# A change to a kernel

A Trainium2 kernel in Tile for eight cores. Each change is traced through the code before it is run; then its result is given, and at the end why.

## The inputs

From the reference program:

~~~python
kernel_name = 'mk_macaron_d1_jaxref_r8_598669'
~~~

The reference program's inputs, by name, type and shape, before any split over the cores:

~~~text
L0_attn_inputs: bfloat16 [4, 1024, 128]
L0_attn_nu_log: bfloat16 [128]
L0_attn_theta_log: bfloat16 [128]
L0_attn_B_re: bfloat16 [128, 128]
L0_attn_B_im: bfloat16 [128, 128]
L0_attn_C_re: bfloat16 [128, 128]
L0_attn_C_im: bfloat16 [128, 128]
L0_attn_D: bfloat16 [128]
L0_attn_gamma_log: bfloat16 [128]
L0_ffn_router_w: bfloat16 [8, 128]
L0_ffn_router_b: bfloat16 [8]
L0_ffn_w1: bfloat16 [8, 1024, 128]
L0_ffn_b1: bfloat16 [8, 1024]
L0_ffn_w2: bfloat16 [8, 128, 512]
L0_ffn_b2: bfloat16 [8, 128]
~~~

## The kernel

This version passes the check below.

~~~python
import contextlib
import math
import concourse.bass as bass
from concourse import mybir
F32 = mybir.dt.float32
F16 = mybir.dt.float16
BF16 = mybir.dt.bfloat16
ACT = mybir.ActivationFunctionType
OP = mybir.AluOpType
AX = mybir.AxisListType
ET = mybir.EngineType
P = 128
Q = P - 1
E = 8
NB = 4
GROUPS = [list(range(8))]
MAGIC = 12582912.0
TRANSPOSES = ((1, (0,)), (1, (1,)), (2, (0, 1)), (1, (2, 3)), (1, (4, 5)), (2, (2, 3, 4, 5)), (1, (6, 7)), (2, (6, 7)))
POOL_TINY = 142
WARM = 10
URGENT = {-40: 0.75, -39: 0.75, -38: 0.75, -37: 0.25, -80: 1}
BOUNCE = ("r3", "R0", "R1")
AHEAD = {"DVE": 100, "ACT": 300, "POOL": 600, "PE": 100}
XD = ("r0", "r1", "r2", "R0", "R1", "R3")
NORM_V = ("r0", "r1", "r2", "l0", "l1", "l2", "l3", "R0", "R1")
OFF1, OFF2 = (0, 2, 4, 6), (0, 1, 3, 5)
FINE = {"P2OFFm0": 2.1, "PRm3": -2, "YLEADM1": 0.1, "YLEADM3": 0.6, "YLEADM2": 1.1, "P2OFFM2": 0.1}
GRAIN = 1
YLEAD, P2OFF, RPR, STEP1, STEP2 = 2, 0.3, -12, 8, 6
SLOTS = {"p1": 2, "p2": 2, "y": 1, "m": 3, "sl": 8, "hh": 6, "p2s": 2}
def bc(ap, d, n):
    ap = ap.unsqueeze(d)
    shape = list(ap.shape)
    shape[d] = n
    return ap.broadcast_to(shape)
def input_shard_spec():
    return {"L0_attn_inputs": (None, ("core_a", "core_b", "hbm"), None)}
class Plan:
    CROSS = 200
    LAT = {
        ("ACT", "DVE"): 152, ("ACT", "POOL"): 180, ("ACT", "PE"): 300, ("ACT", "ACT"): 135,
        ("DVE", "ACT"): 200, ("DVE", "POOL"): 155, ("DVE", "PE"): 285, ("DVE", "DVE"): 127,
        ("POOL", "ACT"): 110, ("POOL", "DVE"): 110, ("POOL", "PE"): 215, ("POOL", "POOL"): 106,
        ("PE", "PE"): 0,
    }
    def __init__(self):
        self.tasks, self.writers, self.at = [], {}, {}
        self.alloc, self.users, self.free = {}, {}, {}
    def add(self, opts, r=(), w=(), pr=0, ps=None):
        k = len(self.tasks)
        self.tasks.append((opts, tuple(r), tuple(w), pr, ps))
        for key in w:
            self.writers.setdefault(key, []).append(k)
        for key in set(r) | set(w):
            self.users.setdefault(key, []).append(k)
    def place(self):
        n = len(self.tasks)
        deps = []
        for k, (opts, r, w, pr, ps) in enumerate(self.tasks):
            d = set()
            for key in r:
                ws = self.writers.get(key, [])
                assert ws or key in self.at, key
                d.update(ws)
            for key in w:
                d.update(j for j in self.writers[key] if j < k)
            deps.append(d - {k})
        start, done, eng_of = {}, {}, {}
        free = dict(self.free)
        holders = {tag: [None] * c for tag, c in SLOTS.items()}
        todo = set(range(n))
        users_left = {}
        order = []
        def slot_time(tag):
            best = None
            for h in holders[tag]:
                if h is None:
                    return 0
                us = self.users[h]
                if all(u in done for u in us):
                    t = max(done[u] for u in us) + (300 if tag in ("p1", "p2", "y", "m") else self.CROSS)
                    best = t if best is None else min(best, t)
            return best
        while any(self.tasks[k][3] < 900 for k in todo):
            best = None
            for k in todo:
                opts, r, w, pr, ps = self.tasks[k]
                if pr >= 900 and free.get("PE", 0) > 9000:
                    continue
                if any(j not in done for j in deps[k]):
                    continue
                st = 0
                if ps is not None:
                    st = slot_time(ps[1])
                    if st is None:
                        continue
                base = max([st] + [self.at[key] for key in r if key in self.at])
                for o, (eng, cost, fn) in enumerate(opts):
                    t = base
                    for j in deps[k]:
                        t = max(t, done[j] + self.LAT.get((eng_of[j], eng), self.CROSS))
                    t = max(t, free.get(eng, 0))
                    c = ((t - AHEAD.get(eng, 0) * URGENT.get(pr, 0)) // GRAIN, pr, o, k, t)
                    if best is None or c < best:
                        best = c
            assert best is not None, [self.tasks[k][1:4] for k in sorted(todo)][:5]
            _, pr, o, k, t = best
            opts, r, w, _, ps = self.tasks[k]
            eng, cost, fn = opts[o]
            if callable(cost):
                cost = cost(t)
            if ps is not None:
                key, tag = ps[0], ps[1]
                hs = holders[tag]
                pick = None
                for i, h in enumerate(hs):
                    tt = 0 if h is None else (max(done[u] for u in self.users[h]) if all(u in done for u in self.users[h]) else None)
                    if tt is not None and (pick is None or tt < pick[0]):
                        pick = (tt, i)
                hs[pick[1]] = key
            start[k], done[k], eng_of[k] = t, t + cost, eng
            free[eng] = t + cost
            todo.discard(k)
            order.append((t, len(order), k, o))
        self.order = sorted(order)
        return max(done.values())
def kernel(tc, ins, outs):
    nc = tc.nc
    out = outs[0]
    x_in = ins["L0_attn_inputs"]
    v, s, g, pe, sp = nc.vector, nc.scalar, nc.gpsimd, nc.tensor, nc.sync
    with contextlib.ExitStack() as st_:
        en = st_.enter_context
        const = en(tc.sbuf_pool(name="const", bufs=1))
        pools = {
            "sl": en(tc.sbuf_pool(name="psl", bufs=SLOTS["sl"])),
            "p2s": en(tc.sbuf_pool(name="pp2s", bufs=SLOTS["p2s"])),
            "hh": en(tc.sbuf_pool(name="phh", bufs=SLOTS["hh"])),
        }
        for tag in ("p1", "p2", "y", "m"):
            pools[tag] = en(tc.psum_pool(name="ps_" + tag, bufs=SLOTS[tag]))
        en(tc.manual_schedule(engines={ET.Pool, ET.SP, ET.PE, ET.Activation, ET.DVE}))
        pl_ = Plan()
        tl = {}
        def sb(key, shape, dt):
            tl[key] = const.tile(shape, dt, name=key.replace(".", "_"))
            return tl[key]
        def pe_cost(cols, n=1):
            return lambda t: cols / (1.2 if t < 4700 else 1.95) + n
        def act_cost(n, ptr=False, sbuf=False):
            return (93 if sbuf else 50) + n / 1.2 + (94 if ptr else 0)
        def dve(n, rate=0.96, extra=0):
            return 65 + n / rate + extra
        def add(eng, cost, fn, r=(), w=(), pr=0, ps=None):
            pl_.add([(eng, cost, fn)], r, w, pr, ps)
        s.preload_act_table(ACT.Exp)
        xb = sb("xb", [P, NB, P], BF16)
        xs = x_in[:, :, :].rearrange("b p d -> p b d")
        sp.dma_start(out=xb[:, 0:1], in_=xs[:, 0:1])
        rwn = sb("rwn", [E, P], BF16)
        vec = sb("vec", [P, 4], BF16)
        for i, k in enumerate(("nu_log", "theta_log", "gamma_log")):
            s.dma_start(out=vec[:, i : i + 1], in_=ins["L0_attn_" + k][:].unsqueeze(1))
        s.dma_start(out=rwn[:], in_=ins["L0_ffn_router_w"][:, :])
        rb = sb("rb", [E, 1], BF16)
        b2n = sb("b2n", [P, P], BF16)
        lrn = sb("lrn", [P, 4, P], BF16)
        pl_.at["x0"], pl_.at["rwn"], pl_.at["vec"] = 2200, 3800, 3400
        for i in range(1, NB):
            pl_.at[f"x{i}"] = 4500
        w1T, w2T = {}, {}
        when = 4500
        for k, es in TRANSPOSES:
            n = len(es)
            if k == 1:
                t = sb(f"w1T{es[0]}", [P, 1, n * 1024], BF16)
                sp.dma_start_transpose(out=t[:], in_=ins["L0_ffn_w1"][es[0] : es[0] + n].rearrange("e h d -> (e h) d"))
            else:
                t = sb(f"w2T{es[0]}", [P, 4, n * P], BF16)
                sp.dma_start_transpose(out=t[:], in_=ins["L0_ffn_w2"][es[0] : es[0] + n].rearrange("e d h -> (e d) h"))
            for i, e in enumerate(es):
                if k == 1:
                    w1T[e] = t[:, 0, i * 1024 : (i + 1) * 1024]
                else:
                    w2T[e] = t[:, :, i * P : (i + 1) * P]
                pl_.at[f"w{k}T{e}"] = when
            size = n * (2 if k == 1 else 1)
            if k == 1 and es[0] == 0:
                sp.dma_start(out=xb[:, 1:4], in_=xs[:, 1:4])
                when += 100
            when += 1180 if size <= 2 else 2004
        pl_.at["loaded"] = when + 500
        pl_.free["SP"] = when - 1500
        w1f = sb("w1f", [P, E, 1024], F16)
        ident = sb("ident", [P, P], F32)
        cmat = sb("cmat", [P, P], BF16)
        x1t = sb("x1t", [P, 2, NB, P], F16)
        NI = P + 8
        io = sb("io", [P, NI], F32)
        nhalf = sb("nhalf", [P, 2], F32)
        identb = sb("identb", [P, P], BF16)
        ident16 = sb("ident16", [P, P], F16)
        sel = sb("sel", [P, E, P], F16)
        rwf = sb("rwf", [E, P], F32)
        rwT = sb("rwT", [P, E], F32)
        def pool_dma(key, fn, pr):
            add("POOL", 531, fn, w=[key + "'"], pr=pr)
            add("DMA" + key, 2000, lambda: None, r=[key + "'"], w=[key], pr=pr)
        add("POOL", 135, lambda: g.memset(ident[:], 1.0), w=["id0"], pr=-100)
        add("POOL", 238, lambda: g.affine_select(out=ident[:], in_=ident[:], pattern=[[-1, P]], compare_op=OP.is_equal, fill=0.0, base=0, channel_multiplier=1), r=["id0"], w=["ident"], pr=-99)
        pool_dma("rb", lambda: g.dma_start(out=rb[:], in_=ins["L0_ffn_router_b"][:].unsqueeze(1)), -97)
        pool_dma("b1row", lambda: g.dma_start(out=w1f[Q:P], in_=ins["L0_ffn_b1"][:, :].unsqueeze(0)), -96)
        add("POOL", 238, lambda: g.affine_select(out=cmat[:], in_=ident[:], pattern=[[0, P]], compare_op=OP.not_equal, fill=-1.0, base=-Q, channel_multiplier=1), r=["ident"], w=["cmat"], pr=-98.5)
        def iotas():
            g.iota(io[:, :P], pattern=[[1, P]], base=0, channel_multiplier=0, allow_small_or_imprecise_dtypes=True)
            g.iota(io[:, P:], pattern=[[-128, 8]], base=128 * 7, channel_multiplier=0, allow_small_or_imprecise_dtypes=True)
        zpad = sb("zpad", [P, 5, P], F16)
        add("POOL", 570, lambda: g.memset(zpad[:], 0.0), w=["evz"], pr=-88)
        add("POOL", 260, iotas, w=["io"], pr=-94)
        add("POOL", 135, lambda: g.memset(b2n[:], 0.0), w=["b2z"], pr=-93.5)
        pool_dma("b2n", lambda: g.dma_start(out=b2n[:E], in_=ins["L0_ffn_b2"][:, :]), -93)
        pl_.tasks[-2] = pl_.tasks[-2][:1] + (("b2z",),) + pl_.tasks[-2][2:]
        evt = sb("evt", [P, NB, P], F16)
        add("POOL", 455, lambda: g.memset(evt[:], 0.0), w=["evz2"], pr=-45)
        add("POOL", 455, lambda: g.memset(x1t[:, 1], 1.0), w=["x1s1"], pr=-70)
        pool_dma("D", lambda: g.dma_start(out=vec[:, 3:4], in_=ins["L0_attn_D"][:].unsqueeze(1)), -72)
        for i, k in enumerate(("B_re", "B_im", "C_re", "C_im")):
            pool_dma("lrn" + str(i), lambda i=i, k=k: g.dma_start(out=lrn[:, i], in_=ins["L0_attn_" + k][:, :]), -71)
        add("DVE", 70, lambda: v.memset(nhalf[:], -0.5), w=["nhalf"], pr=-100)
        epst = sb("epst", [P, 1], F32)
        add("DVE", 70, lambda: v.memset(epst[:], 1e-5), w=["epst"], pr=-100)
        x32s = sb("x32s", [P, 3, P], F32)
        add("DVE", 470, lambda: v.memset(x32s[:], 1.0), w=["x32s"], pr=-98)
        add("DVE", 541, lambda: v.memset(x1t[:, 0], 1.0), w=["x1s0"], pr=-99)
        add("DVE", 135, lambda: v.tensor_copy(out=identb[:], in_=ident[:]), r=["ident"], w=["identb"], pr=-60)
        add("DVE", 135, lambda: v.tensor_copy(out=ident16[:], in_=ident[:]), r=["ident"], w=["ident16"], pr=-85)
        add("ACT", 947, lambda: s.activation(out=sel[:], in_=ident[:, :E].unsqueeze(2).broadcast_to([P, E, P]), func=ACT.Copy), r=["ident"], w=["sel"], pr=-99)
        add("DVE", 135, lambda: v.tensor_scalar(out=rwf[:], in0=rwn[:], scalar1=0.5, scalar2=None, op0=OP.mult), r=["rwn"], w=["rwf0"], pr=-90)
        add("DVE", 135, lambda: v.tensor_scalar(out=rwf[:, :Q], in0=rwf[:, :Q], scalar1=rwf[:, Q:], scalar2=None, op0=OP.subtract), r=["rwf0"], w=["rwf1"], pr=-90)
        add("DVE", 70, lambda: v.tensor_scalar(out=rwf[:, Q:], in0=rb[:], scalar1=0.5, scalar2=None, op0=OP.mult), r=["rb", "rwf1"], w=["rwf"], pr=-90)
        def new(key, tag, shape, dt):
            tl[key] = pools[tag].tile(shape, dt, name=tag, tag=tag)
            return tl[key]
        def prw():
            pe.transpose(new("prw", "m", [P, E], F32)[:], rwf[:], ident[:E, :E])
        add("PE", 60, prw, r=["rwf", "ident"], w=["prw"], pr=-90, ps=("prw", "m"))
        add("DVE", 73, lambda: v.tensor_copy(out=rwT[:], in_=tl["prw"][:]), r=["prw"], w=["rwT"], pr=-90)
        warm = sb("warm", [P, 512], BF16)
        add("DVE", 141, lambda: v.memset(warm[:], 0.0), w=["warm"], pr=-101)
        def warm_up():
            t = new("wps", "m", [P, 512], F32)
            for _ in range(9):
                pe.matmul(t[:], lhsT=warm[:, :P], rhs=warm[:], start=True, stop=True)
        add("PE", 9 * 428, warm_up, r=["warm"], w=["wps"], pr=-200, ps=("wps", "m"))
        for i in range(WARM):
            key = f"wps{i}"
            add("PE", pe_cost(512), lambda key=key: pe.matmul(new(key, "m", [P, 512], F32)[:], lhsT=warm[:, :P], rhs=warm[:], start=True, stop=True), r=["warm", "wps"], w=[key], pr=900 + i, ps=(key, "m"))
        ex = sb("ex", [P, 3], F32)
        nnu = sb("nnu", [P, 2], F32)
        th = sb("th", [P, 1], F32)
        r0 = sb("r0", [P, 2, P], F32)
        r1 = sb("r1", [P, P], F32)
        wm = sb("wm", [P, 7], F32)
        ang = sb("ang", [P, 2, NI], F32)
        rnd = sb("rnd", [P, 2, NI], F32)
        trig = sb("trig", [P, 2, NI], F32)
        trg = sb("trg", [P, 2, P], F16)
        tr16 = sb("tr16", [P, 2, P], F16)
        wtab = sb("wtab", [P, 2, 16, 2], F32)
        wc = sb("wc", [P, 2, E, 2], F32)
        t16 = sb("t16", [P, 2, P], F16)
        lrT = sb("lrT", [P, 6, P], BF16)
        dD = sb("dD", [P, P], F16)
        df = sb("df", [P, 1], F32)
        TP = -92
        add("ACT", 96, lambda: s.activation(out=ex[:], in_=vec[:, 0:3], func=ACT.Exp), r=["vec"], w=["ex"], pr=TP)
        def nnus():
            v.tensor_scalar(out=nnu[:, 0:1], in0=ex[:, 0:1], scalar1=-1.0, scalar2=None, op0=OP.mult)
            v.tensor_scalar(out=nnu[:, 1:2], in0=ex[:, 0:1], scalar1=128.0, scalar2=None, op0=OP.mult)
            v.tensor_scalar(out=th[:], in0=ex[:, 1:2], scalar1=1.0 / (2 * math.pi), scalar2=None, op0=OP.mult)
        add("DVE", 210, nnus, r=["ex"], w=["nnu"], pr=TP)
        def exps():
            s.activation(out=r1[:], in_=io[:, :P], func=ACT.Exp, bias=nnu[:, 0:1], scale=nnu[:, 0:1])
            s.activation(out=wm[:], in_=io[:, P : P + 7], func=ACT.Exp, bias=nnu[:, 1:2], scale=nnu[:, 0:1])
            s.preload_act_table_set("silu_and_others")
        add("ACT", 387 + 286 + 1283, exps, r=["nnu", "io"], w=["exps"], pr=TP)
        LP = -50
        add("POOL", 594, lambda: g.tensor_scalar(out=ang[:, 0], in0=io[:], scalar1=th[:], scalar2=None, op0=OP.mult), r=["nnu", "io"], w=["ang0"], pr=LP)
        add("POOL", 512, lambda: g.tensor_scalar(out=ang[:, 1], in0=ang[:, 0], scalar1=0.25, scalar2=None, op0=OP.add), r=["ang0"], w=["ang1"], pr=LP)
        add("POOL", 1079, lambda: g.tensor_scalar(out=rnd[:], in0=ang[:], scalar1=MAGIC, scalar2=MAGIC, op0=OP.add, op1=OP.subtract), r=["ang1"], w=["rnd"], pr=LP)
        add("POOL", 712, lambda: g.tensor_tensor(out=ang[:], in0=ang[:], in1=rnd[:], op=OP.subtract), r=["rnd"], w=["ang2"], pr=LP)
        add("ACT", 320, lambda: s.activation(out=trig[:], in_=ang[:], func=ACT.Sin, scale=6.283184), r=["ang2", "exps"], w=["trig"], pr=LP)
        add("POOL", 241, lambda: g.memset(r0[:], 0.0), w=["r0z"], pr=LP)
        add("POOL", 335, lambda: g.tensor_copy(out=r0[:, :, 1:], in_=r1[:, 0:1].unsqueeze(1).broadcast_to([P, 2, P - 1])), r=["r0z", "exps"], w=["r0"], pr=LP)
        add("POOL", 894, lambda: g.tensor_scalar(out=trg[:], in0=trig[:, :, :P], scalar1=ex[:, 2:3], scalar2=None, op0=OP.mult), r=["trig"], w=["trg"], pr=LP)
        add("POOL", 336, lambda: g.tensor_copy(out=tr16[:], in_=trig[:, :, :P]), r=["trig"], w=["tr16"], pr=LP)
        add("POOL", 55, lambda: g.memset(wtab[:], 0.0), w=["wtz"], pr=LP)
        def wtabs():
            for a in range(2):
                g.tensor_tensor(out=wtab[:, a, :7, a], in0=trig[:, 1, P : P + 7], in1=wm[:], op=OP.mult)
            g.tensor_tensor(out=wtab[:, 1, :7, 0], in0=trig[:, 0, P : P + 7], in1=wm[:], op=OP.mult)
            g.tensor_scalar(out=wtab[:, 0, :7, 1], in0=wtab[:, 1, :7, 0], scalar1=-1.0, scalar2=None, op0=OP.mult)
        add("POOL", 765, wtabs, r=["trig", "wtz"], w=["wtab"], pr=LP)
        add("POOL", 600, lambda: g.tensor_tensor(out=t16[:], in0=trig[:, :, :P], in1=bc(r1[:], 1, 2), op=OP.mult), r=["trig", "exps"], w=["t16"], pr=LP)
        add("POOL", 124, lambda: g.tensor_copy(out=df[:], in_=vec[:, 3:4]), r=["D"], w=["df"], pr=LP)
        add("POOL", 574, lambda: g.tensor_scalar(out=dD[:], in0=ident[:], scalar1=df[:], scalar2=None, op0=OP.mult), r=["df", "ident"], w=["dD"], pr=LP)
        pid = v.partition_id()
        add("DVE", 77, lambda: v.tensor_copy(out=wc[:], in_=wtab[:, :, bass.ds(7 - pid, E), :]), r=["wtab"], w=["wc"], pr=LP)
        def plr():
            t = new("plr", "m", [P, 4, P], BF16)
            for i in range(4):
                pe.transpose(t[:, i], lrn[:, i], identb[:])
        add("PE", pe_cost(512, 4), plr, r=["lrn0", "lrn1", "lrn2", "lrn3", "identb"], w=["plr"], pr=LP, ps=("plr", "m"))
        pl_.add([("ACT", 478, lambda: s.activation(out=lrT[:, 0:4], in_=tl["plr"][:], func=ACT.Copy)), ("DVE", 598, lambda: v.tensor_copy(out=lrT[:, 0:4], in_=tl["plr"][:]))], r=["plr"], w=["lrT"], pr=LP)
        add("POOL", 812, lambda: g.tensor_scalar(out=lrT[:, 4:6], in0=lrT[:, 2:4], scalar1=-1.0, scalar2=None, op0=OP.mult), r=["lrT"], w=["lrN"], pr=LP)
        def prep(e):
            for h in range(2):
                hs = slice(h * 512, h * 512 + 512)
                key, tag = f"pf{e}.{h}", f"p{h + 1}"
                def mm(key=key, tag=tag, hs=hs):
                    pe.matmul(new(key, tag, [P, 512], F32)[:], lhsT=cmat[:], rhs=w1T[e][:, hs], start=True, stop=True)
                add("PE", pe_cost(512), mm, r=[f"w1T{e}", "cmat"], w=[key], pr=e - 1.5, ps=(key, tag))
                pl_.add(
                    [
                        ("ACT", 478, lambda key=key, hs=hs: s.activation(out=w1f[:Q, e, hs], in_=tl[key][:Q], func=ACT.Copy)),
                        ("DVE", 598, lambda key=key, hs=hs: v.tensor_copy(out=w1f[:Q, e, hs], in_=tl[key][:Q])),
                    ],
                    r=[key],
                    w=[f"w1f{e}.{h}"],
                    pr=e - 1.5,
                )
        def layernorm(n, src, skey, pr, dt=F32):
            st, mv = sb(n + ".st", [P, 6], F32), sb(n + ".mv", [P, 2], F32)
            ve, rs, nm, xn = sb(n + ".ve", [P, 1], F32), sb(n + ".rs", [P, 1], F32), sb(n + ".nm", [P, 1], F32), sb(n + ".xn", [P, P], dt)
            add("DVE", 202, lambda: v.bn_stats(out=st[:], in_=src()), r=[skey], w=[n + ".st"], pr=pr)
            add("DVE", 75, lambda: v.bn_aggr(out=mv[:], in_=st[:]), r=[n + ".st"], w=[n + ".mv"], pr=pr)
            add("POOL", POOL_TINY, lambda: g.tensor_tensor(out=ve[:], in0=mv[:, 1:2], in1=epst[:], op=OP.add), r=[n + ".mv", "epst"], w=[n + ".ve"], pr=pr)
            add("POOL", 505, lambda: g.tensor_tensor(out=rs[:], in0=ve[:], in1=nhalf[:, 0:1], op=OP.pow), r=[n + ".ve", "nhalf"], w=[n + ".rs"], pr=pr)
            if n not in NORM_V:
                add("POOL", 233, lambda: g.tensor_scalar(out=nm[:], in0=mv[:, 0:1], scalar1=rs[:], scalar2=-1.0, op0=OP.mult, op1=OP.mult), r=[n + ".rs"], w=[n + ".nm"], pr=pr)
                add("ACT", 387, lambda: s.activation(out=xn[:], in_=src(), func=ACT.Identity, scale=rs[:], bias=nm[:]), r=[n + ".nm", skey, "exps"], w=[n + ".xn"], pr=pr)
            else:
                add("DVE", 256, lambda: v.tensor_scalar(out=xn[:], in0=src(), scalar1=mv[:, 0:1], scalar2=rs[:], op0=OP.subtract, op1=OP.mult), r=[n + ".rs", skey], w=[n + ".xn"], pr=pr)
            idt, ikey = (ident, "ident") if dt == F32 else (ident16, "ident16")
            add("PE", pe_cost(256 if dt == F32 else 128), lambda: pe.transpose(new(n + ".pt", "m", [P, P], dt)[:], xn[:], idt[:]), r=[n + ".xn", ikey], w=[n + ".pt"], pr=pr, ps=(n + ".pt", "m"))
        def route(n, src, skey, x1_, x1key, pr):
            layernorm(n, src, skey, pr)
            x32 = x32s[:, (int(n[1]) + (n[0] == "R")) % 3]
            mx, sm = sb(n + ".mx", [P, 8], F32), sb(n + ".sm", [P, 1], F32)
            tn = sb(n + ".tn", [P, E], F32)
            gts = zpad[:, (int(n[1]) + (n[0] == "R")) % 3]
            gt = gts[:, :E]
            g16, xg = sb(n + ".g16", [P, P], F16), sb(n + ".xg", [P, E, P], F16)
            add("ACT", 158, lambda: s.activation(out=x32[:Q], in_=tl[n + ".pt"][:Q], func=ACT.Copy), r=[n + ".pt", "x32s"], w=[n + ".x32"], pr=pr)
            add("ACT", 158, lambda: s.activation(out=x1_[:Q], in_=tl[n + ".pt"][:Q], func=ACT.Copy), r=[n + ".pt", x1key], w=[n + ".x1"], pr=pr + 0.01)
            mk = sb(n + ".mk", [P, E], F32)
            def ml():
                pe.matmul(new(n + ".pl", "m", [P, E], F32)[:], lhsT=x32, rhs=rwT[:], start=True, stop=True)
            add("PE", 60, ml, r=[n + ".x32", "rwT"], w=[n + ".pl"], pr=pr, ps=(n + ".pl", "m"))
            add("DVE", 77, lambda: v.max(out=mx[:], in_=tl[n + ".pl"][:]), r=[n + ".pl"], w=[n + ".mx"], pr=pr)
            add("DVE", 130, lambda: v.tensor_scalar(out=sm[:], in0=mx[:, 0:1], scalar1=mx[:, 1:2], scalar2=-1.0, op0=OP.add, op1=OP.mult), r=[n + ".mx"], w=[n + ".sm"], pr=pr)
            add("ACT", 160, lambda: s.activation(out=tn[:], in_=tl[n + ".pl"][:], func=ACT.Tanh, scale=2.0, bias=sm[:]), r=[n + ".sm", n + ".pl", "exps"], w=[n + ".t0"], pr=pr)
            add("DVE", 138, lambda: v.tensor_scalar(out=mk[:], in0=tl[n + ".pl"][:], scalar1=mx[:, 1:2], scalar2=None, op0=OP.is_ge), r=[n + ".mx", n + ".pl"], w=[n + ".mk"], pr=pr + 0.01)
            add("DVE", 77, lambda: v.scalar_tensor_tensor(out=gt, in0=tn[:], scalar=1.0, in1=mk[:], op0=OP.add, op1=OP.mult), r=[n + ".t0", n + ".mk", "evz"], w=[n + ".gt"], pr=pr)
            add("PE", pe_cost(128), lambda: pe.transpose(new(n + ".pg", "m", [P, P], F16)[:], gts, ident16[:]), r=[n + ".gt", "ident16"], w=[n + ".pg"], pr=pr, ps=(n + ".pg", "m"))
            pl_.add([("ACT", 158, lambda: s.activation(out=g16[:], in_=tl[n + ".pg"][:], func=ACT.Copy, scale=0.5)), ("DVE", 198, lambda: v.tensor_scalar(out=g16[:], in0=tl[n + ".pg"][:], scalar1=0.5, scalar2=None, op0=OP.mult))], r=[n + ".pg"], w=[n + ".g16"], pr=pr)
            if n in BOUNCE:
                gd, gb = nc.dram_tensor(n + "gd", (E, P), F16, kind="Internal"), sb(n + ".gb", [P, E, P], F16)
                add("SP", 450, lambda: sp.dma_start(out=gd[:, :], in_=g16[:E]), r=[n + ".g16"], w=[n + ".gq"], pr=pr)
                add("NETa" + n, 2000, lambda: None, r=[n + ".gq"], w=[n + ".gd"], pr=pr)
                add("SP", 450, lambda: sp.dma_start(out=gb[:], in_=bc(gd[:, :], 0, P)), r=[n + ".gd"], w=[n + ".gr"], pr=pr)
                add("NETb" + n, 2200, lambda: None, r=[n + ".gr"], w=[n + ".gb"], pr=pr)
                for e0 in range(0, E, 4):
                    add(
                        "DVE",
                        332,
                        lambda e0=e0: v.tensor_tensor(out=xg[:, e0 : e0 + 4], in0=gb[:, e0 : e0 + 4], in1=bc(x1_, 1, 4), op=OP.mult),
                        r=[n + ".gb", n + ".x1"],
                        w=[n + f".xg{e0}"],
                        pr=pr + 0.02,
                    )
                return
            for e0 in range(0, E, 4):
                key = n + f".pb{e0}"
                def mm(e0=e0, key=key):
                    t = new(key, "m", [P, 4, P], F32)
                    for j in range(4):
                        pe.matmul(t[:, j], lhsT=sel[:, e0 + j], rhs=g16[:], start=True, stop=True)
                add("PE", pe_cost(512, 4), mm, r=[n + ".g16", "sel"], w=[key], pr=pr + 0.02, ps=(key, "m"))
                if n in XD:
                    add(
                        "DVE",
                        602,
                        lambda e0=e0, key=key: v.tensor_tensor(out=xg[:, e0 : e0 + 4], in0=tl[key][:], in1=bc(x1_, 1, 4), op=OP.mult),
                        r=[key, n + ".x1"],
                        w=[n + f".xg{e0}"],
                        pr=pr + 0.02,
                    )
                    continue
                gb = sb(n + f".gb{e0}", [P, 4, P], F16)
                add("ACT", 478, lambda key=key, gb=gb: s.activation(out=gb[:], in_=tl[key][:], func=ACT.Copy), r=[key], w=[n + f".gb{e0}"], pr=pr + 0.02)
                add(
                    "DVE",
                    332,
                    lambda e0=e0, gb=gb: v.tensor_tensor(out=xg[:, e0 : e0 + 4], in0=gb[:], in1=bc(x1_, 1, 4), op=OP.mult),
                    r=[n + f".gb{e0}", n + ".x1"],
                    w=[n + f".xg{e0}"],
                    pr=pr + 0.02,
                )
        def moe(n, rn, x1_, pr):
            for e in range(E):
                u = f"{n}.{e}"
                def m1(e=e, u=u):
                    t = new(u + ".p1", "p1", [P, 4, P], F32)
                    for j in range(4):
                        pe.matmul(t[:, j], lhsT=w1f[:, e, j * P : (j + 1) * P], rhs=x1_, start=True, stop=True)
                def m2(e=e, u=u):
                    t = new(u + ".p2", "p2", [P, 4, P], F32)
                    for j in range(4):
                        pe.matmul(t[:, j], lhsT=w1f[:, e, 512 + j * P : 512 + (j + 1) * P], rhs=tl[rn + ".xg"][:, e], start=True, stop=True)
                def my(e=e, u=u):
                    if e == 0:
                        y = new(n + ".y", "y", [P, P], F32)
                        pe.matmul(y[:], lhsT=tl[rn + ".g16"][:], rhs=b2n[:], start=True, stop=False)
                    y, hh = tl[n + ".y"], tl[u + ".hh"]
                    for j in range(4):
                        pe.matmul(y[:], lhsT=hh[:, j], rhs=w2T[e][:, j], start=False, stop=e == E - 1 and j == 3)
                q = pr + e + FINE.get("PR" + n, 0)
                add("PE", pe_cost(512, 4), m1, r=[f"w1f{e}.0", "b1row", rn + ".x1"], w=[u + ".p1"], pr=q, ps=(u + ".p1", "p1"))
                add("PE", pe_cost(512, 4), m2, r=[f"w1f{e}.1", "b1row", rn + f".xg{e // 4 * 4}"], w=[u + ".p2"], pr=q + FINE.get("P2OFF" + n, P2OFF), ps=(u + ".p2", "p2"))
                add("ACT", 478, lambda u=u: s.activation(out=new(u + ".sl", "sl", [P, 4, P], F16)[:], in_=tl[u + ".p1"][:], func=ACT.Silu), r=[u + ".p1", "exps"], w=[u + ".sl"], pr=q, ps=(u + ".sl", "sl"))
                if n != "m0" and e in (OFF1 if n[0] == "m" else OFF2):
                    add("ACT", 478, lambda u=u: s.activation(out=new(u + ".p2s", "p2s", [P, 4, P], F16)[:], in_=tl[u + ".p2"][:], func=ACT.Copy), r=[u + ".p2"], w=[u + ".p2s"], pr=q, ps=(u + ".p2s", "p2s"))
                    add(
                        "POOL",
                        1107,
                        lambda u=u: g.tensor_tensor(out=new(u + ".hh", "hh", [P, 4, P], F16)[:], in0=tl[u + ".p2s"][:], in1=tl[u + ".sl"][:], op=OP.mult),
                        r=[u + ".p2s", u + ".sl"],
                        w=[u + ".hh"],
                        pr=q,
                        ps=(u + ".hh", "hh"),
                    )
                else:
                    add(
                        "DVE",
                        602,
                        lambda u=u: v.tensor_tensor(out=new(u + ".hh", "hh", [P, 4, P], F16)[:], in0=tl[u + ".p2"][:], in1=tl[u + ".sl"][:], op=OP.mult),
                        r=[u + ".p2", u + ".sl"],
                        w=[u + ".hh"],
                        pr=q,
                        ps=(u + ".hh", "hh"),
                    )
                add(
                    "PE",
                    pe_cost(640 if e == 0 else 512, 4),
                    my,
                    r=[u + ".hh", f"w2T{e}", rn + ".g16", "b2n"],
                    w=[n + ".y"],
                    pr=q - FINE.get("YLEAD" + n, YLEAD),
                    ps=(n + ".y", "y") if e == 0 else None,
                )
        def resid(n, yn, src, skey, dt, pr):
            o = sb(n, [P, P], dt)
            add("DVE", 202, lambda: v.scalar_tensor_tensor(out=o[:], in0=tl[yn][:], scalar=0.5, in1=src(), op0=OP.mult, op1=OP.add), r=[yn, skey], w=[n], pr=pr)
            return o
        every = [evt[:16, i] for i in range(NB)]
        ends = [sb(f"ends{i}", [2, P], F16) for i in range(NB)]
        oev = [sb(f"oev{i}", [P, 8 * P], BF16) for i in range(NB)]
        box = {}
        def lru(i, x1, xkey, pr):
            n = f"l{i}"
            layernorm(n, lambda: x1[:], xkey, pr, dt=F16)
            x16, u16 = sb(n + ".x16", [P, P], F16), sb(n + ".u16", [P, 2, P], F16)
            mc, ms, vv = sb(n + ".mc", [P, 2, P], F16), sb(n + ".ms", [P, 2, P], F16), sb(n + ".vv", [P, 2, P], F16)
            z, cq = sb(n + ".z", [P, 2, P], F16), sb(n + ".cq", [P, 4, P], F16)
            qp, q = sb(n + ".qp", [P, 2, 16], F32), sb(n + ".q", [P, 2], F32)
            zc, zs = sb(n + ".zc", [P, 2, P], F16), sb(n + ".zs", [P, 2, P], F16)
            x1p, x2 = sb(n + ".x1p", [P, P], F32), sb(f"x2_{i}", [P, P], F32)
            pl_.add([("ACT", 158, lambda: s.activation(out=x16[:], in_=tl[n + ".pt"][:], func=ACT.Copy)), ("DVE", 198, lambda: v.tensor_copy(out=x16[:], in_=tl[n + ".pt"][:]))], r=[n + ".pt"], w=[n + ".x16"], pr=pr)
            def mu():
                t = new(n + ".pu", "m", [P, 2, P], F32)
                for c in range(2):
                    pe.matmul(t[:, c], lhsT=lrT[:, c], rhs=x16[:], start=True, stop=True)
            add("PE", pe_cost(256, 2), mu, r=[n + ".x16", "lrT"], w=[n + ".pu"], pr=pr, ps=(n + ".pu", "m"))
            pl_.add([("ACT", 264, lambda: s.activation(out=u16[:], in_=tl[n + ".pu"][:], func=ACT.Copy)), ("DVE", 332, lambda: v.tensor_copy(out=u16[:], in_=tl[n + ".pu"][:]))], r=[n + ".pu"], w=[n + ".u16"], pr=pr)
            add("DVE", 202, lambda: v.tensor_tensor(out=mc[:], in0=u16[:], in1=bc(trg[:, 1], 1, 2), op=OP.mult), r=[n + ".u16", "trg"], w=[n + ".mc"], pr=pr)
            add("DVE", 202, lambda: v.tensor_tensor(out=ms[:], in0=u16[:], in1=bc(trg[:, 0], 1, 2), op=OP.mult), r=[n + ".u16", "trg"], w=[n + ".ms"], pr=pr)
            def fv():
                v.tensor_tensor(out=vv[:, 0], in0=mc[:, 0], in1=ms[:, 1], op=OP.add)
                v.tensor_tensor(out=vv[:, 1], in0=mc[:, 1], in1=ms[:, 0], op=OP.subtract)
            add("DVE", 270, fv, r=[n + ".mc", n + ".ms"], w=[n + ".vv"], pr=pr)
            def fz():
                v.tensor_tensor_scan(
                    out=z[:].rearrange("p a t -> p (a t)"),
                    data0=r0[:].rearrange("p a t -> p (a t)"),
                    data1=vv[:].rearrange("p a t -> p (a t)"),
                    initial=0.0,
                    op0=OP.mult,
                    op1=OP.add,
                )
            add("DVE", 582, fz, r=[n + ".vv", "r0"], w=[n + ".z"], pr=pr)
            zp = zpad[:, 3 + i % 2]
            add("DVE", 66, lambda: v.tensor_copy(out=zp[:, :2], in_=z[:, :, P - 1]), r=[n + ".z", "evz"], w=[n + ".ze"], pr=pr)
            add("PE", pe_cost(128), lambda: pe.transpose(new(n + ".pn", "m", [P, P], F16)[:], zp, ident16[:]), r=[n + ".ze", "ident16"], w=[n + ".pn"], pr=pr, ps=(n + ".pn", "m"))
            pl_.add([("ACT", 158, lambda: s.activation(out=ends[i][:], in_=tl[n + ".pn"][:2], func=ACT.Copy)), ("DVE", 198, lambda: v.tensor_copy(out=ends[i][:], in_=tl[n + ".pn"][:2]))], r=[n + ".pn"], w=[n + ".ends"], pr=pr)
            def send():
                cc = box["cc"]
                inc = cc.remote_dma_broadcast_einops(every[i], ends[i][:], remote_sem=cc.sems[i], repeat="R p f -> S (R p) f")
                cc.wait_inc(cc.sems[i], inc, acquire=[every[i]])
            add("POOL", 100, send, r=[n + ".ends", "cc"], w=[n + ".sent"], pr=pr)
            add(f"NET{i}", 450, lambda: None, r=[n + ".sent"], w=[n + ".ev"], pr=pr)
            add("DVE", 202, lambda: v.tensor_tensor(out=zc[:], in0=z[:], in1=bc(tr16[:, 1], 1, 2), op=OP.mult), r=[n + ".z", "tr16"], w=[n + ".zc"], pr=pr + 0.1)
            add("DVE", 202, lambda: v.tensor_tensor(out=zs[:], in0=z[:], in1=bc(tr16[:, 0], 1, 2), op=OP.mult), r=[n + ".z", "tr16"], w=[n + ".zs"], pr=pr + 0.1)
            def mo():
                t = new(n + ".pc", "m", [P, P], F32)
                cre, ncre, ncim = lrT[:, 2], lrT[:, 4], lrT[:, 5]
                pe.matmul(t[:], lhsT=x16[:], rhs=dD[:], start=True, stop=False)
                pe.matmul(t[:], lhsT=zc[:, 0], rhs=cre, start=False, stop=False)
                pe.matmul(t[:], lhsT=zc[:, 1], rhs=ncim, start=False, stop=False)
                pe.matmul(t[:], lhsT=zs[:, 1], rhs=ncre, start=False, stop=False)
                pe.matmul(t[:], lhsT=zs[:, 0], rhs=ncim, start=False, stop=True)
            add("PE", pe_cost(640, 5), mo, r=[n + ".zc", n + ".zs", n + ".x16", "lrN", "dD"], w=[n + ".pc"], pr=pr + 0.1, ps=(n + ".pc", "m"))
            add("DVE", 202, lambda: v.tensor_tensor(out=x1p[:], in0=tl[n + ".pc"][:], in1=x1[:], op=OP.add), r=[n + ".pc", xkey], w=[n + ".x1p"], pr=pr + 0.1)
            def mq():
                pe.matmul(new(n + ".pq", "m", [P, 16], F32)[:], lhsT=evt[:, i], rhs=ident16[:, :16], start=True, stop=True)
            add("PE", 70, mq, r=[n + ".ev", "ident16"], w=[n + ".pq"], pr=pr, ps=(n + ".pq", "m"))
            add("DVE", 100, lambda: v.tensor_tensor(out=qp[:], in0=bc(tl[n + ".pq"][:], 1, 2), in1=wc[:].rearrange("p a c k -> p a (c k)"), op=OP.mult), r=[n + ".pq", "wc"], w=[n + ".qp"], pr=pr)
            add("DVE", 100, lambda: v.tensor_reduce(out=q[:], in_=qp[:], op=OP.add, axis=AX.X), r=[n + ".qp"], w=[n + ".q"], pr=pr)
            for a, cs in enumerate((lrT[:, 2:6:3], lrT[:, 4:6])):
                add("DVE", 196, lambda a=a, cs=cs: v.tensor_scalar(out=cq[:, 2 * a : 2 * a + 2], in0=cs, scalar1=q[:, a : a + 1], scalar2=None, op0=OP.mult), r=[n + ".q", "lrT", "lrN"], w=[n + f".cq{a}"], pr=pr)
            def mc_():
                t = new(n + ".pd", "m", [P, P], F32)
                for a, j in ((1, 0), (0, 1), (0, 2), (1, 3)):
                    pe.matmul(t[:], lhsT=t16[:, a], rhs=cq[:, j], start=j == 0, stop=j == 3)
            add("PE", pe_cost(512, 4), mc_, r=[n + ".cq0", n + ".cq1", "t16"], w=[n + ".pd"], pr=pr, ps=(n + ".pd", "m"))
            add("DVE", 202, lambda: v.tensor_tensor(out=x2[:], in0=tl[n + ".pd"][:], in1=x1p[:], op=OP.add), r=[n + ".pd", n + ".x1p"], w=[f"x2_{i}"], pr=pr)
            return x2
        def open_cc():
            box["cc"] = en(tc.collective(replica_groups=GROUPS, shared_outs=every + [t[:] for t in oev], sems=2 * NB))
        add("POOL", 1100, open_cc, r=["loaded", "evz2"], w=["cc"], pr=50)
        for e in range(E):
            prep(e)
        for i in range(NB):
            src = lambda i=i: xb[:, i]
            route(f"r{i}", src, f"x{i}", x1t[:, 0, i], "x1s0", -80 + i if i == 0 else RPR + STEP1 * (i - 1))
        for i in range(NB):
            moe(f"m{i}", f"r{i}", x1t[:, 0, i], STEP1 * i)
        for i in range(NB):
            x1 = resid(f"x1_{i}", f"m{i}.y", lambda i=i: xb[:, i], f"x{i}", F32, -40 + i)
            x2 = lru(i, x1, f"x1_{i}", -40 + i)
            route(f"R{i}", lambda x2=x2: x2[:], f"x2_{i}", x1t[:, 1, i], "x1s1", -40 + i)
            moe(f"M{i}", f"R{i}", x1t[:, 1, i], STEP1 * 3 + 8 + STEP2 * i)
            o = resid(f"o{i}", f"M{i}.y", lambda x2=x2: x2[:], f"x2_{i}", BF16, -40 + i)
            def fin(i=i, o=o):
                cc = box["cc"]
                inc = cc.remote_dma_broadcast_einops(oev[i][:], o[:], remote_sem=cc.sems[NB + i], repeat="R (a b) f -> S (R a) (b f)", sizes={"a": 16, "b": 8})
                cc.wait_inc(cc.sems[NB + i], inc, acquire=[oev[i][:]])
                sp.dma_start(out=out[i].rearrange("(r a b) d -> (r a) (b d)", r=8, b=8), in_=oev[i][:])
            add("POOL", 100, fin, r=[f"o{i}", "cc"], w=[f"fin{i}"], pr=-40 + i)
        total = pl_.place()
        print("planned", total)
        for t, _, k, o in pl_.order:
            pl_.tasks[k][0][o][2]()
~~~

## The check

Each version is built for the chip and then run in the instruction-level simulator with its race detector on. The run must end, and the outputs must be finite and agree with the reference within bounds. A version can fail by a data race, a semaphore race, a deadlock, NaN or inf, wrong values, a read of memory that it has not written, or a refusal by the build. The simulator fills memory that was never written with NaN and refuses most reads of bytes that still belong to an earlier tile. Tile gives a tile its slot at its first write; tiles of one tag take their slots in the order in which the code first writes them, while other ready work may be reordered; a deadlock over slots is found when the kernel is built.

## Change 1, to the kernel above

~~~diff
--- before.py
+++ after.py
@@ -465,7 +465,8 @@
             return o
         every = [evt[:16, i] for i in range(NB)]
         ends = [sb(f"ends{i}", [2, P], F16) for i in range(NB)]
-        oev = [sb(f"oev{i}", [P, 8 * P], BF16) for i in range(NB)]
+        oev = [sb(f"oev{i}", [P, 8 * P], BF16) for i in range(NB - 1)]
+        oev += [sb(f"oev{NB - 1}{h}", [P // 2, 8 * P], BF16) for h in "ab"]
         box = {}
         def lru(i, x1, xkey, pr):
             n = f"l{i}"
@@ -536,7 +537,7 @@
             add("DVE", 202, lambda: v.tensor_tensor(out=x2[:], in0=tl[n + ".pd"][:], in1=x1p[:], op=OP.add), r=[n + ".pd", n + ".x1p"], w=[f"x2_{i}"], pr=pr)
             return x2
         def open_cc():
-            box["cc"] = en(tc.collective(replica_groups=GROUPS, shared_outs=every + [t[:] for t in oev], sems=2 * NB))
+            box["cc"] = en(tc.collective(replica_groups=GROUPS, shared_outs=every + [t[:] for t in oev], sems=2 * NB + 1))
         add("POOL", 1100, open_cc, r=["loaded", "evz2"], w=["cc"], pr=50)
         for e in range(E):
             prep(e)
@@ -553,9 +554,14 @@
             o = resid(f"o{i}", f"M{i}.y", lambda x2=x2: x2[:], f"x2_{i}", BF16, -40 + i)
             def fin(i=i, o=o):
                 cc = box["cc"]
-                inc = cc.remote_dma_broadcast_einops(oev[i][:], o[:], remote_sem=cc.sems[NB + i], repeat="R (a b) f -> S (R a) (b f)", sizes={"a": 16, "b": 8})
-                cc.wait_inc(cc.sems[NB + i], inc, acquire=[oev[i][:]])
-                sp.dma_start(out=out[i].rearrange("(r a b) d -> (r a) (b d)", r=8, b=8), in_=oev[i][:])
+                halves = 1 if i < NB - 1 else 2
+                for h in range(halves):
+                    n, dst, sem = P // halves, oev[i + h], cc.sems[NB + i + h]
+                    inc = cc.remote_dma_broadcast_einops(dst[:], o[h * n : h * n + n], remote_sem=sem, repeat="R (a b) f -> S (R a) (b f)", sizes={"a": n // 8, "b": 8})
+                    cc.wait_inc(sem, inc, acquire=[dst[:]])
+                for h in range(halves):
+                    to = out[i].rearrange("(r h a b) d -> h r a (b d)", r=8, h=halves, b=8)[h]
+                    sp.dma_start(out=to, in_=oev[i + h][:].rearrange("(r a) f -> r a f", r=8))
             add("POOL", 100, fin, r=[f"o{i}", "cc"], w=[f"fin{i}"], pr=-40 + i)
         total = pl_.place()
         print("planned", total)
~~~

### Trace

1. Hunks in order.
 - `oev` becomes three `[P, 8 * P]` BF16 tiles, plus `oev3a` and `oev3b` of `[64, 1024]`. They are persistent `const` tiles, with no rotating tag and no PSUM.
 - `open_cc` asks for `2 * NB + 1` = 9 semaphores. `shared_outs` becomes four `evt` slices plus five `oev` tiles.
 - `fin` loops over `halves`, which is 1 for i = 0..2 and 2 for i = 3. It picks `oev[i + h]` and `cc.sems[NB + i + h]`, sends `o[h * n : h * n + n]`, then stores with new patterns on both sides of the SP DMA.

2. List indices. For i = 0, 1, 2 with h = 0: `oev[0..2]` and `sems[4..6]`. For i = 3: h = 0 gives `oev[3]` (3a) and `sems[7]`; h = 1 gives `oev[4]` (3b) and `sems[8]`. The last valid semaphore index is 8 and the last tile index is 4. The `lru` sends use `sems[0..3]`. Each of the nine semaphores therefore serves one broadcast only, and no increment of one half can meet the wait of the other.

3. Space. Each `oev` tile takes 1024 × 2 = 2048 bytes per partition, and a 64-row tile still reserves its bytes on all partitions. The growth is 2 KiB. A rough sum (w1T 16 KiB, w2T 8, w1f 16, eight routes about 40, four lru sets about 24, pools 16, the rest under 40) stays far below the roughly 208 KiB usable.

4. Broadcast for i = 0 (also 1 and 2). `n` = 128 and `a` = 16, `b` = 8, so `o[0:128]` is the whole tile and the einops string is unchanged. The destination has 8 × 16 = 128 partitions of 8 × 128 = 1024 elements. This is the former transfer exactly.

5. Broadcast for i = 3. `n` = 64, `a` = 8, `b` = 8. The source is `o[0:64]`, then `o[64:128]`; both are inside the `[128, 128]` BF16 tile that `resid` writes whole. The destination has (R a) = 64 partitions and (b f) = 1024 columns, which matches `[P // 2, 8 * P]`. Core R fills partitions 8R..8R+7, so eight cores fill all 64 rows of each half tile. No row of either tile stays unwritten.

6. Does the row order agree with the store? Destination row 8R + a, column b·128 + f of half h holds core R's local row 64h + 8a + b. The store uses `"(r h a b) d -> h r a (b d)"` with r = 8, b = 8, h = 2. A core holds 128 rows, so `out[i]` has 1024 and a = 1024 / 128 = 8. The output row is 128r + 64h + 8a + b, which is the same token. For h = 1, r = 7, a = 7, b = 7 it is 896 + 64 + 56 + 7 = 1023, the last row. The two halves cover disjoint rows, so the two stores do not overlap in DRAM.

7. The same with `halves` = 1: a = 1024 / 64 = 16, and `[0]` removes a size-1 dim. The target `[8, 16, 1024]` has row 128r + 8a + b, equal to the old `"(r a b) d -> (r a) (b d)"`.

8. Shapes of the two DMA sides. For i < 3: `[8, 16, 1024]` against `"(r a) f -> r a f"` of 128 partitions, `[8, 16, 1024]`. For i = 3: `[8, 8, 1024]` on both sides. `(b d)` is contiguous in DRAM, with b stepping 128 elements.

9. Is the SBUF side legal? The view makes `a` a second dim that steps one whole partition. The Trainium skill's DMA page warns that a non-leading SBUF dim stepping whole partitions builds but mis-addresses, because the DGE takes partitions from dim 0 only. Taken as a literal three-dim pattern, `[[8 rows, 8], [1 row, 8], [1, 1024]]` would read past the row of partitions 0, 8, 16 and so on. This suspicion is serious, and it covers all four stores.

10. Testing it further: the page's example `(k p) f -> p k f` swaps the order, so its two partition dims cannot be folded. Here r steps 8 rows (16 for i < 3) and `a` counts exactly that many, so both dims describe one run of 64 (or 128) consecutive partitions, equal to `[[row, 64], [1, 1024]]`. The DRAM side at i = 3 does not fold (r steps 16384 elements, 8 × 1024 = 8192), but DRAM has no partition rule. Whether the lowering folds the SBUF side is not in the printed lines. One printed line leans toward yes: the einops broadcast takes `R (a b) f` with `(a b)` on the partitions of `o`, the same in-order split of a source's partitions, and that line yields right values in the passing kernel. It goes through a helper, so this is support and not proof.

11. Ordering of store after arrival. Each half has `cc.wait_inc(sem, inc, acquire=[dst[:]])` before the store that reads `oev[i + h]`, in the same trace order as before. Both waits precede both stores. The acquire names the very tile that the SP DMA reads, so each store depends on its own half's arrival.

12. Could two sends around a wait deadlock? Every core runs the same order: send 3a, wait 3a, send 3b, wait 3b. Send 3a depends only on `o3`, computed locally from data already received through `sems[3]`. No core's first send needs another core's second. Even a wait that blocks Pool is satisfied.

13. Reuse and early arrival. `oev3a` and `oev3b` are written once, by the broadcasts, after `open_cc`; both are registered through `[t[:] for t in oev]`. No local compute instruction or `dma_start` writes them. The source `o3` is written once by DVE and only read after.

14. Plan effects. `fin3` keeps its reads `o3` and `cc`, its cost and its priority, so the planned order and every slot order are unchanged.

15. Weighing. Indices, shapes, row mapping, semaphores and waits all close. The riskiest new access is `oev[i + h][:].rearrange("(r a) f -> r a f", r=8)` as an SBUF DMA source. Step 10's in-order fold is what closes it, though only partly. If it is not folded, the stores would read foreign bytes or be refused. The forecast is a pass, with that reservation.

Verdict before the run: it passes the check (chance of passing: 62 in 100).

### Result

The version read memory that it had not written, or went out of bounds.

~~~text
concourse.bass_interp.WorkerFailure: Worker process crashed during simulation: 3 (exit code 1), 4 (exit code 1), 8 (exit code 1)
Worker 3 raised ValueError: oev0_188: access pattern [[16384, 8], [1, 16384]] at element offset 0, with 2-byte elements, spans bytes [0, 32768) of each partition, counted from the tensor's first byte there, but the tensor's bytes there are [0, 2048). On trn2 a run past the end does not wrap into the next partition: it lands on whatever is allocated after the tensor in the same one. Keep the access inside the tensor, or allocate one tensor that covers the whole range
(The other workers' errors are in this exception's `raised`, and on stderr.)
~~~

## Trying a fix

Step 9 found this: `"(r a) f -> r a f"` makes the message's `[[16384, 8], [1, 16384]]` on `oev0`, 32768 bytes against 2048, because `a` merged with `f`. Partitions must stay in dim 0. At i = 3 DRAM rows do not fold, so each sender's 8-partition slice likely needs its own store.

~~~diff
--- before.py
+++ after.py
@@ -561,6 +561,9 @@
                     cc.wait_inc(sem, inc, acquire=[dst[:]])
                 for h in range(halves):
-                    to = out[i].rearrange("(r h a b) d -> h r a (b d)", r=8, h=halves, b=8)[h]
-                    sp.dma_start(out=to, in_=oev[i + h][:].rearrange("(r a) f -> r a f", r=8))
+                    runs = 1 if halves == 1 else 8
+                    m = P // (halves * runs)
+                    to = out[i].rearrange("(r h a b) d -> h r a (b d)", r=runs, h=halves, b=8)[h]
+                    for r in range(runs):
+                        sp.dma_start(out=to[r], in_=oev[i + h][r * m : r * m + m])
             add("POOL", 100, fin, r=[f"o{i}", "cc"], w=[f"fin{i}"], pr=-40 + i)
         total = pl_.place()
~~~

Every SBUF source is now a plain slice: 128 partitions for i below 3, and 8 partitions of 1024 elements for each of 16 stores at i = 3. DRAM rows 128r + 64h + 8a + b still cover all 1024 once. Each read stays behind its acquire. The run failed at `oev0`, so the half broadcasts from 64 source rows and the ninth semaphore may be untested; that is the main remaining risk. Chance of passing: 84 in 100.

The patched version passed the check.

The run confirms that plain SBUF slices end the out-of-range read, and that the half broadcasts and ninth semaphore work in the simulator; the patched version was not run on a chip. The patch cures the fault and adds no wait. The split of the last block stays; its two intended stores become 16 smaller ones. The try says that each sender's slice "needs" its own store; no other form was tested. No other printed store has the same slip.

## Why change 1 failed

The deciding rule is on the DMA and SBUF pages of the Trainium skill: partitions come from dim 0 alone, and later steps run along that same partition, past the end of the tensor's row if they are too long. Before the change, `in_=oev[i][:]` kept all 128 partitions in dim 0 and left the regrouping to the DRAM side. By the same arithmetic each half tile would have asked for 16384 bytes out of 2048 (not run).

The fault is real on the chip too: the DMA page says such an access builds, runs and reads whatever follows in the same partition, so wrong bytes would reach `out`.

The trace in hindsight. Step 10 went wrong. Step 9 had quoted the right rule and the right line, and saw that every store was covered, but its count of four is false: the code makes five, one each for i = 0, 1 and 2 and two for i = 3. Step 10 then assumed that r and `a` fold into "one run of 64 (or 128) consecutive partitions". The rule names any non-leading dim that steps whole partitions; the in-order split gets no exemption. Step 15 took over that fold as what closes the access, and its forecast of a pass fell with it.

The support drawn from `repeat="R (a b) f -> S (R a) (b f)"` concerned a helper given a plain slice of `o`, and showed nothing about a view passed to `sp.dma_start`. Writing out steps and counts for `oev[0]` would have shown the failure.

Step 12 listed the waits as places in an execution order. By default `cc.wait_inc` executes nothing; later accesses to `dst` wait. Its finding of no deadlock does not suffer. The row mapping in steps 5 and 6 holds: the patched version keeps it for the last block and passes.

To carry over. When a change gives the SBUF side of a DMA a dim after the first that steps whole partitions, write out steps and counts per dim: dim 0 alone selects partitions (only a destination walked through a DGE shape register is exempt), so regroup on the DRAM side, or issue one DMA per plain partition slice.
